# A change to a kernel

A Trainium2 kernel in raw Bass. Each change is traced through the code before it is run; then its result is given, and at the end why.

## The inputs

From the reference program:

~~~python
kernel_name = 'mk_xattn_ffn_d2_seqx_r8_758b27'
~~~

The reference program's inputs, by name, type and shape:

~~~text
x: float32 [32, 64, 512]
ctx_4096: float32 [32, 64, 512]
L0_ffn_lora_A: float32 [8, 16, 512]
L0_ffn_lora_B: float32 [8, 512, 16]
L0_ffn_W: float32 [512, 512]
L0_ffn_bias: float32 [512]
L0_ffn_lora_weights: float32 [8]
L1_xattn_Wq: float32 [512, 512]
L1_xattn_bq: float32 [512]
L1_xattn_Wk: float32 [512, 128]
L1_xattn_bk: float32 [128]
L1_xattn_Wv: float32 [512, 128]
L1_xattn_bv: float32 [128]
L1_xattn_Wo: float32 [512, 512]
L1_xattn_bo: float32 [512]
L1_ffn_gate_w: float32 [512, 8]
L1_ffn_up_w: float32 [512, 1024]
L1_ffn_down_w: float32 [1024, 512]
L1_ffn_fc1_w: float32 [512, 256]
L1_ffn_fc2_w: float32 [256, 512]
L1_ffn_expert_w: float32 [256, 256]
L1_ffn_ln_gamma: float32 [512]
L1_ffn_ln_beta: float32 [512]
~~~

## The kernel

This version passes the check below. Parts that the changes do not touch are left out, as marked.

~~~python
from contextlib import ExitStack
import concourse.bass as bass
import numpy as np
from concourse import mybir
ALU = mybir.AluOpType
ACT = mybir.ActivationFunctionType
AX = mybir.AxisListType
F32 = mybir.dt.float32
F32R = mybir.dt.float32r
BF16 = mybir.dt.bfloat16
P = 128
BATCHES, SEQ, D = 32, 64, 512
TOKENS = BATCHES * SEQ
NT = TOKENS // P
DC = D // P
# ... lines 16 to 18 left out
NKV, GROUPS, HD = 8, 4, 16
# ... lines 20 to 22 left out
INNER, LAT, EXPERTS = 1024, 256, 8
IC = INNER // P
# ... lines 25 to 59 left out
def constants():
# ... lines 61 to 63 left out
    for b in range(2):
        rows = slice(SEQ * b, SEQ * b + SEQ)
# ... lines 66 to 82 left out
def wait(eng, sem, value):
    if not (isinstance(value, int) and value <= 0):
        eng.wait_ge(sem, value)
def build(nc, x, ctx_in, ctx_tr, lora_a, lora_bt, w0_t, b0, lora_w, wq, bq, wk, bk, wv, bv, wo, bo,
# ... lines 87 to 92 left out
    with ExitStack() as ctx:
        def sb(name, shape, dt=F32, stack=ctx):
            return stack.enter_context(nc.sbuf_tensor(name, shape, dt))
        def sem(name):
            return ctx.enter_context(nc.semaphore(name))
# ... lines 98 to 100 left out
        wide = ctx.enter_context(nc.psum_tensor("wide", [P, 1024], F32))
        bank = [ps_a[:, 0:512], ps_a[:, 512:1024], ps_b[:, 0:512], ps_b[:, 512:1024],
                singles[0][:], singles[1][:], wide[:, 0:512], wide[:, 512:1024]]
        small = sb("small", [P, SEL0 - FIRST])
        ident = small[:, IDENT0 - FIRST:IDENT0 - FIRST + P]
# ... lines 106 to 124 left out
        up_h, up_l = sb("up_h", [P, DC * INNER], F32R), sb("up_l", [P, DC * INNER], F32R)
# ... lines 126 to 159 left out
        prod2 = one("prod2", [P, 2, 2, D])
        x_res = one("x_res", [P, D])
        xn2 = one("xn2", [P, D])
        blank = xn2
        bn1, mv1, va1, rs1 = one("bn1", [P, 6]), one("mv1", [P, 2]), one("va1", [P, 1]), one("rs1", [P, 1])
        nm1, nb1, nm2, nb2 = (one(n, [P, 1]) for n in ("nm1", "nb1", "nm2", "nb2"))
        bn2, mv2, va2, rs2 = one("bn2", [P, 6]), one("mv2", [P, 2]), one("va2", [P, 1]), one("rs2", [P, 1])
        pass1.close()
        x3b, x3c = sb("x3b", [P, D]), sb("x3c", [P, D])
        t4_h, t4_l = sb("t4_h", [P, D], F32R), sb("t4_l", [P, D], F32R)
        ht_h, ht_l = sb("ht_h", [P, D], F32R), sb("ht_l", [P, D], F32R)
        down_h, down_l, down_raw = [None] * 2, [None] * 2, [None] * 2
        def down_weight(c):
            down_h[c] = sb(f"down_h{c}", [P, DC * D], F32R)
            with ExitStack() as tmp:
                down_raw[c] = sb(f"down_raw{c}", [P, DC * D], stack=tmp)
            down_l[c] = sb(f"down_l{c}", [P, DC * D], F32R)
        down_weight(1)
        x3, xn4 = sb("x3", [P, D]), sb("xn4", [P, D])
        k_pairs = xn4[0:GUARD].rearrange("r (p n) -> r p n", p=PAIRS)
        down_weight(0)
        qt_h, qt_l = sb("qt_h", [P, D], F32R), sb("qt_l", [P, D], F32R)
        qt_b = sb("qt_b", [P, 2, GROUPS, SEQ], BF16)
        kt_h, kt_l = sb("kt_h", [P, P], F32R), sb("kt_l", [P, P], F32R)
        k_stack = sb("k_stack", [P, PAIRS, 2, P], F32R)
        q_stack = sb("q_stack", [P, PAIRS, D], F32R)
        kbd_b = sb("kbd_b", [P, 2, PART * SEQ], BF16)
        gmax = sb("gmax", [P, 2, 2, 2, PART])
        probs = sb("probs", [P, 2, PAIRS, GROUPS * SEQ])
        with ExitStack() as tmp:
            y = sb("y", [P, GROUPS, 2, SEQ], stack=tmp)
        y_l = sb("y_l", [P, D], F32R)
        y_flat = y[:].rearrange("p g b q -> p (g b q)")
        y_h = sb("y_h", [P, D], F32R)
        x2_res = sb("x2_res", [P, D])
        lg, rw = sb("lg", [P, TOP]), sb("rw", [P, 1])
        stage2 = sb("stage2", [P, INNER + 2 * D])
        act2, routed, z = stage2[:, 0:INNER], stage2[:, INNER:INNER + D], stage2[:, INNER + D:]
        bn4, mv4, va4, rs4 = (sb(n, [P, w]) for n, w in (("bn4", 6), ("mv4", 2), ("va4", 1), ("rs4", 1)))
        bn5, mv5, va5, rs5 = (sb(n, [P, w]) for n, w in (("bn5", 6), ("mv5", 2), ("va5", 1), ("rs5", 1)))
        SEMS = """down_in down_hi down_lo vbd_zero
            tile_loaded ctx2_loaded res2_loaded out_stored
            bn3_s mv3_s va3_s rs3_s xn3_s bn4_s mv4_s va4_s rs4_s xn4_s bn5_s mv5_s va5_s rs5_s zn_s
            ct_hi ct_lo kv_ps kv_s qx_ps qx_hi qx_lo qy_ps q_s
# ... lines 204 to 210 stand in the diff
            nm1_s nb1_s nm2_s nb2_s x_loaded ctx_loaded res_loaded bn1_s mv1_s va1_s rs1_s xn1_s
            q_ps qf_s k_ps prod_s v_ps vf_s vsw_s corr_ps tops_s shift_s exp_s rep_s sum_s inv_s sub_s wgt_s
            wt_ps wt_s wf_ps prod2_s o_ps x1_s bn2_s mv2_s va2_s rs2_s xn2_s
            xt_ps xt_s xt_lo ffn_ps x2_raw x2_res x2_s x2_stored x2_odd_stored""".split()
        S = {name: sem(name) for name in SEMS}
        x2_stored = (S["x2_stored"], S["x2_odd_stored"])
        block = ctx.enter_context(nc.Block())
        def cols(w, c, n):
            return w[:, c * n:(c + 1) * n]
        def rows(dram, t):
            return dram[bass.ts(t, P), :]
        LEAD = 3
        def pass1_loop(body, peeled=lambda i: None):
            for i in range(-LEAD, NT):
                body(i)
                peeled(i)
        LORA_BANK, MERGE_BANK, EF_BANK = (6, 7, 5, 6), (4, 6, 7, 4), (3, 4)
        LAST = NT - 1
        def live(t):
            return not isinstance(t, int) or 0 <= t < NT
        LEAD2 = 4
        MOVES = 16 * 2 * PAIRS
        EARLY = NT - 2
        def early(i, later=0):
            return isinstance(i, int) and i == EARLY + later
        def final(t):
            return isinstance(t, int) and t == NT - 1
        def closing(i):
            return isinstance(i, int) and i == NT - 2
        def short(t):
            return isinstance(t, int) and t >= NT - 2
        def opening(i):
            return isinstance(i, int) and i == -1
        def act_of(t):
            return probs[:, 0].rearrange("p a b -> p (a b)") if final(t) else act2
        def routed_of(t):
            return probs[:, 1, 0:2].rearrange("p a b -> p (a b)") if isinstance(t, int) and t == NT - 2 else routed
        def z_of(t):
# ... lines 249 to 256 stand in the diff
            return bank[4 if isinstance(t, int) and t == 0 else 5]
        def xt_bank(t):
            return bank[3 if t == LAST else 5]
        def layer_bank(t):
            return bank[5 if t == LAST else 7]
        def capped(n, t):
            return n * (min(max(t, 0), NT) if isinstance(t, int) else t)
        def pass2_loop(eng, body, turn_one, turn_two):
            turn_one()
            turn_two()
            for i in range(3 - LEAD2, 2):
                body(i)
            with eng.Fori(2, NT - LEAD2) as i:
                body(i)
            for i in range(NT - LEAD2, NT + 1):
                body(i)
        wo_v = wo.rearrange("h d g n -> (h d) g n")
        up_v = up_w.rearrange("(c p) n -> p c n", p=P)
        down_v = down_w.rearrange("(c p) n -> p c n", p=P)
        wq_v = wq.rearrange("(c p) n -> p c n", p=P)
        two = [s[:].rearrange("p (c n) -> p c n", c=2) for s in stage]
        four = [s[:].rearrange("p (c n) -> p c n", c=4) for s in stage]
        wk_v, wv_v = wk.rearrange("(c p) n -> p c n", p=P), wv.rearrange("(c p) n -> p c n", p=P)
        PIECES = []
        for n in range(2):
            PIECES.append(([(two[n], wq_v[:, 2 * n:2 * n + 2, :])], wq_h, wq_l, n))
        PIECES.append(([(four[0][:, :, 0:KVW], wk_v), (four[0][:, :, KVW:2 * KVW], wv_v)], wkv_h, wkv_l, 0))
        for n in range(2):
            PIECES.append(([(two[1 - n], wo_v[:, 2 * n:2 * n + 2, :])], wo_h, wo_l, n))
        for n in range(DC):
            PIECES.append(([(stage[(n + 1) % 2][:], up_v[:, n, :])], up_h, up_l, n))
        FIRST_UP = 5
        stage_in = (S["stage_in"], S["stage_odd_in"])
        LANDED = [16 * sum(len(PIECES[m][0]) for m in range(n % 2, n + 1, 2)) for n in range(len(PIECES))]
        def piece_of(i):
            return i - 1 if 0 <= i - 1 < len(PIECES) else None
        @block.sync
        def _(sp):
            sp.dma_start(small[:], small_in[:, FIRST:SEL0]).then_inc(S["const_in"], 16)
            sp.dma_start(x_in[:], rows(x_rows, 0)).then_inc(S["x_loaded"], 16)
            sp.dma_start(dft[:], dft_in).then_inc(S["dft_loaded"], 16)
            sp.dma_start(ctx_t[:], rows(ctx_rows, 0)).then_inc(S["ctx_loaded"], 16)
            sp.dma_start(first[:], small_in[:, 0:FIRST]).then_inc(S["first_in"], 16)
# ... lines 300 to 307 left out
            def load2(t):
                if live(t):
                    if isinstance(t, int) and t < 2:
                        sp.wait_ge(x2_stored[t], 16)
                        sp.wait_ge(S["xn1_s"], NT)
                        sp.wait_ge(S["v_ps"], NT)
# ... lines 314 to 353 left out
            def stacked(t):
                if live(t):
                    wait(sp, S["s_ps"], 2 * t)
                    sp.wait_ge(S["qt_hi"], t + 1)
                    for part in range(2):
                        for p in range(PAIRS):
                            sp.dma_start(q_stack[STACK * part:STACK * (part + 1), p, :].bitcast(F32),
# ... lines 361 to 372 left out
            def turn_one():
# ... lines 374 to 376 left out
                sp.wait_ge(S["x1_s"], NT)
                residual(0)
                load2(2)
                sp.wait_ge(S["xt_ps"], NT)
                down_load(0)
                store(LAST - 1)
            def turn_two():
                stacked(1)
                store(LAST)
                for stored in x2_stored:
                    sp.wait_ge(stored, 8 * NT)
                sp.wait_ge(S["rt_ps"], DC)
                down_load(1)
            def body2(i):
# ... lines 391 to 394 left out
                if live(t):
                    sp.wait_ge(S["o_s"], t + 1)
                    sp.dma_start(rows(out_rows, t), z_of(t)).then_inc(S["out_stored"], 16)
            pass2_loop(sp, body2, turn_one, turn_two)
            sp.wait_ge(S["out_stored"], 16 * NT)
        @block.scalar
        def _(act):
            def stack(out, halves, parts):
                for part in parts:
                    for p in range(PAIRS):
                        last = act.activation(out[STACK * part:STACK * (part + 1), p, :],
                                              halves[STACK * p:STACK * (p + 1), :].bitcast(F32), ACT.Copy)
                return last
            def context_high(t):
                if live(t):
                    act.wait_ge(S["ctx2_loaded"], 16 * (t + 1))
                    wait(act, S["kv_ps"], t)
                    act.activation(ct_h[:], ctx2[:], ACT.Copy).then_inc(S["ct_hi"], 1)
            def query_high(t):
                if live(t):
                    act.wait_ge(S["qx_ps"], t + 1)
                    wait(act, S["qy_ps"], t)
                    act.activation(xt_h[:], turned_bank(t), ACT.Copy).then_inc(S["qx_hi"], 1)
            def layer_in(t):
                if live(t):
                    act.wait_ge(S["xt_ps"], t + 1)
                    wait(act, S["ffn_ps"], t)
                    act.activation(x1t_h[:], xt_bank(t), ACT.Copy)
                    wait(act, S["xt_lo"], t)
                    act.activation(x1t[:], xt_bank(t), ACT.Copy).then_inc(S["xt_s"], 1)
            def layer_out(t):
                if live(t):
                    act.wait_ge(S["ffn_ps"], t + 1)
                    wait(act, x2_stored[t % 2], 16 * (t // 2))
                    act.activation(x2s[t % 2][:], layer_bank(t), ACT.Copy).then_inc(S["x2_raw"], 1)
            def experts_out(c):
                act.wait_ge(S["ef_ps"], c + 1)
                act.activation(ex_fc2[:, c, :], bank[EF_BANK[c]], ACT.Copy).then_inc(S["ef_ready"], 1)
# ... lines 433 to 437 left out
            def turned_high(t):
                if live(t):
                    act.wait_ge(S["qkt_ps"], t + 1)
                    wait(act, S["kbd_s"], 3 * t)
                    act.activation(kt_h[:], bank[1][:, 0:P], ACT.Copy).then_inc(S["kt_hi"], 1)
                    wait(act, S["qt_lo"], t)
                    wait(act, S["qs_s"], MOVES * t)
                    act.activation(qt_h[:], bank[0], ACT.Copy).then_inc(S["qt_hi"], 1)
                    wait(act, S["g_ps"], 2 * t)
                    act.activation(qt_b[:].rearrange("p b g q -> p g b q"),
                                   bank[0].rearrange("p (g b q) -> p g b q", g=GROUPS, b=2), ACT.Copy
                                   ).then_inc(S["qt_bs"], 1)
            def body(i):
                t = i + 2
                if live(t):
                    act.wait_ge(S["q_ps"], t + 1)
                    wait(act, S["prod_s"], t)
                    act.activation(qf[:], ps_a[:], ACT.Copy).then_inc(S["qf_s"], 1)
                layer_in(i - 1)
                if i == -2:
                    act.wait_ge(S["lora_in"], 16 * 3)
                    act.activation(coef_scaled[:], coef[:], ACT.Copy, scale=float(LORA_SCALE)).then_inc(S["coef_ready"], 1)
                    act.wait_ge(S["coef_ready"], 1)
                    act.activation(b_t[:], b_raw[:], ACT.Copy, scale=coef_scaled[:]).then_inc(S["bt_ready"], 1)
                if i == -1:
                    for c in range(DC):
                        act.wait_ge(S["w0_add"], c + 1)
                        act.activation(w0_h[:, c, 0:D], w0_sum[:, c, :], ACT.Copy).then_inc(S["w0_hi"], 1)
                n = piece_of(i)
                if n is not None:
                    hi, part = PIECES[n][1], PIECES[n][3]
# ... lines 469 to 472 left out
                    act.activation(cols(hi, part, PIECE), stage[n % 2][:], ACT.Copy).then_inc(S["stage_hi"], 1)
# ... lines 474 to 476 left out
                if live(t):
                    act.wait_ge(S["wt_ps"], t + 1)
                    wait(act, S["wf_ps"], t)
                    act.activation(wt[:], bank[5], ACT.Copy).then_inc(S["wt_s"], 1)
# ... lines 481 to 486 left out
                if live(t):
# ... lines 488 to 490 left out
                    act.activation(v[:, 0].rearrange("p b n -> p (b n)"), ps_b[:], ACT.Copy).then_inc(S["vf_s"], 1)
# ... lines 492 to 499 left out
                if live(t):
                    act.activation(v[0:SEQ, 1].rearrange("p b n -> p (b n)"), ps_b[SEQ:P, :], ACT.Copy)
                    act.activation(v[SEQ:P, 1].rearrange("p b n -> p (b n)"), ps_b[0:SEQ, :], ACT.Copy
# ... lines 503 to 507 left out
            def peeled(i):
                if i == -1:
                    act.wait_ge(S["gate_in"], 16)
                    act.activation(rt_h[:, :, D:], gate_raw[:], ACT.Copy).then_inc(S["gate_split"], 1)
# ... lines 512 to 519 left out
            def y_high(t):
                if live(t):
                    act.wait_ge(S["y_s"], 2 * t + 2)
                    wait(act, S["wo_ps"], t)
                    act.activation(y_h[:], y_flat, ACT.Copy).then_inc(S["y_hi"], 1)
# ... lines 525 to 529 left out
            def guard_rows(t):
                if live(t):
                    act.wait_ge(S["gmt_ps"], t + 1)
                    wait(act, S["s_ps"], 2 * t)
                    act.wait_ge(S["sel_s"], 3)
                    for p in range(PAIRS):
                        last = act.activation(q_stack[GUARD:GUARD + NKV, p, :], bank[1][0:NKV, :],
                                              ACT.Copy, scale=-1.0)
                    last.then_inc(S["ngm_s"], 1)
            def weights_of(t, b):
                if live(t):
                    act.wait_ge(S["s_ps"], 2 * t + b + 1)
                    if b == 0:
                        wait(act, S["pv_ps"], 2 * t)
                    act.activation(probs[:, b].rearrange("p a b -> p (a b)"), wide[:], ACT.Exp, scale=HD ** -0.5
                                   ).then_inc(S["probs_s"], 1)
            def down_high(c):
                act.wait_ge(S["down_in"], 16 * (c + 1))
                act.activation(down_h[c][:], down_raw[c][:], ACT.Copy).then_inc(S["down_hi"], 1)
            def merged_high(c):
                act.wait_ge(S["rt_ps"], c + 1)
                act.activation(rt_h[:, c, 0:D], bank[MERGE_BANK[c]], ACT.Copy).then_inc(S["rt_hi"], 1)
            def turn_one():
                context_high(1)
                second_norm(LAST)
                layer_out(LAST - 1)
                keys_stacked(0)
                experts_out(1)
                query_high(1)
                layer_in(LAST)
                guard_rows(0)
                weights_of(0, 0)
                weights_of(0, 1)
            def turn_two():
                turned_high(1)
                layer_out(LAST)
                merged_high(0)
                context_high(2)
                keys_stacked(1)
                y_high(0)
                merged_high(1)
                merged_high(2)
                queries_stacked(1)
                merged_high(3)
                guard_rows(1)
                query_high(2)
                weights_of(1, 0)
# ... lines 577 to 586 stand in the diff
                    act.wait_ge(S["t4_ps"], t + 1)
                    wait(act, S["rt_out_ps"], 2 * t)
                    act.activation(t4_h[:], bank[4], ACT.Copy).then_inc(S["t4_hi"], 1)
                turned_high(i + 3)
                t = i
                if live(t) and not final(t):
                    hidden_high(t, 0)
                if live(t):
                    wait(act, S["o_s"], t)
                    act.wait_ge(S["x3b_s"], t + 1)
                    act.activation(x3c[:], x3b[:], ACT.Copy).then_inc(S["x3c_s"], 1)
                context_high(i + 4)
# ... lines 599 to 613 stand in the diff
                    guard_rows(2)
                    query_high(3)
                    down_high(1)
                else:
                    query_high(i + 4)
                    guard_rows(i + 3)
                weights_of(i + 3, 0)
                t = i + 1
                if live(t):
                    act.wait_ge(S["rt_out_ps"], 2 * t + 2)
                    wait(act, S["kv_s"], capped(1, t + 4))
                    act.wait_ge(S["rw_s"], t + 1)
                    wait(act, *((S["pv_ps"], 2 * NT) if isinstance(t, int) and t == NT - 2 else
                                (S["z_s"], t - 1 if final(t) else t)))
                    act.activation(routed_of(t)[:, HALF:], bank[4][:, 0:HALF], ACT.Copy, scale=rw[:])
                    act.activation(routed_of(t)[:, 0:HALF], bank[2][:, HALF:], ACT.Copy, scale=rw[:]
                                   ).then_inc(S["routed_s"], 1)
                if closing(i):
                    hidden_high(NT - 1, 1)
                weights_of(i + 3, 1)
            pass2_loop(act, body2, turn_one, turn_two)
        @block.gpsimd
        def _(pool):
            def rstd(t, mv, var, rs, n):
                pool.wait_ge(S[f"mv{n}_s"], t + 1)
                pool.tensor_tensor(var[:], mv[:, 1:2], eps, ALU.add).then_inc(S[f"va{n}_s"], 1)
                pool.wait_ge(S[f"va{n}_s"], t + 1)
                pool.tensor_tensor(rs[:], var[:], half, ALU.pow).then_inc(S[f"rs{n}_s"], 1)
            def normaliser(t, mv, var, rs, nm, nb, n):
                rstd(t, mv, var, rs, n)
                pool.tensor_tensor(nm[:], mv[:, 0:1], minus, ALU.mult).then_inc(S[f"nm{n}_s"], 1)
                pool.wait_ge(S[f"rs{n}_s"], t + 1)
                pool.wait_ge(S[f"nm{n}_s"], t + 1)
                pool.tensor_tensor(nb[:], nm[:], rs[:], ALU.mult).then_inc(S[f"nb{n}_s"], 1)
            def layer_low(t):
                if live(t):
                    pool.wait_ge(S["xt_s"], t + 1)
                    wait(pool, S["ffn_ps"], t)
                    pool.tensor_tensor(x1t_l[:], x1t[:], x1t_h[:].bitcast(F32), ALU.subtract).then_inc(S["xt_lo"], 1)
            def layer_sum(t):
                if live(t):
                    x2_t = x2s[t % 2]
                    pool.wait_ge(S["x2_raw"], t + 1)
                    pool.tensor_tensor(x2_t[:], x2_t[:], x1[t % 3][:], ALU.add).then_inc(S["x2_res"], 1)
# ... lines 658 to 660 left out
            def body(i):
                t = i + 1
                if live(t):
# ... lines 664 to 666 left out
                    pool.tensor_tensor(wgt[:], weight[:, :, 0:SEQ], kept_not[:], ALU.subtract).then_inc(S["sub_s"], 1)
# ... lines 668 to 684 left out
                if i == -1:
                    for c in range(DC):
                        pool.wait_ge(S["w0_hi"], c + 1)
                        pool.tensor_tensor(w0_l[:, c, 0:D], w0_sum[:, c, :], w0_h[:, c, 0:D].bitcast(F32), ALU.subtract
# ... lines 689 to 692 left out
                if n is not None:
                    hi, lo, part = PIECES[n][1:]
                    pool.wait_ge(S["stage_hi"], n + 1)
                    pool.tensor_tensor(cols(lo, part, PIECE), stage[n % 2][:], cols(hi, part, PIECE).bitcast(F32), ALU.subtract
# ... lines 697 to 709 left out
            def y_low(t):
                if live(t):
                    pool.wait_ge(S["y_hi"], t + 1)
                    wait(pool, S["wo_ps"], t)
                    pool.tensor_tensor(y_l[:], y_flat, y_h[:].bitcast(F32),
                                       ALU.subtract).then_inc(S["y_lo"], 1)
# ... lines 716 to 748 left out
            def body2(i):
                t = i - 1
                if live(t) and not short(t):
                    pool.wait_ge(S["zn_s"], t + 1)
                    pool.tensor_tensor(z[:], z[:], gamma_all[:], ALU.mult).then_inc(S["zg_s"], 1)
                    pool.wait_ge(S["zg_s"], t + 1)
                    pool.wait_ge(S["x3c_s"], t + 1)
                    pool.tensor_tensor(z[:], z[:], x3c[:], ALU.add).then_inc(S["o_s"], 1)
# ... lines 757 to 769 left out
                if live(t):
                    pool.wait_ge(S["relu_s"], 2 * t + 2)
                    pool.tensor_tensor(act_of(t), act_of(t), act_of(t), ALU.mult).then_inc(S["h_s"], 1)
# ... lines 773 to 776 left out
        def wait_alone(eng, sem, value, done, times):
            value = value if isinstance(value, int) else eng.snap(eng.to_reg(value))
            eng.wait_ge(done, times)
            wait(eng, sem, value)
        @block.vector
        def _(dve):
# ... lines 783 to 785 left out
            def context_low(t):
                if live(t):
                    dve.wait_ge(S["ct_hi"], t + 1)
                    wait(dve, S["kv_ps"], t)
                    dve.tensor_tensor(ct_l[:], ctx2[:], ct_h[:].bitcast(F32), ALU.subtract
# ... lines 791 to 795 left out
            def normalised(t):
                if live(t):
                    dve.wait_ge(S["rs3_s"], t + 1)
                    dve.tensor_scalar(xn3[:], xn3[:], mv3[:, 0:1], rs3[:], ALU.subtract, ALU.mult
                                      ).then_inc(S["xn3_s"], 1)
            def keys_values(t):
                if live(t):
# ... lines 803 to 808 left out
                    dve.tensor_tensor(xt_l[:], turned_bank(t), xt_h[:].bitcast(F32), ALU.subtract
                                      ).then_inc(S["qx_lo"], 1)
# ... lines 811 to 818 left out
            def body(i):
# ... lines 820 to 840 left out
                if early(i, 1):
                    dve.wait_ge(S["vbd_zero"], 2)
                    dve.wait_ge(S["prod2_s"], NT)
# ... lines 844 to 872 left out
                if live(t):
# ... lines 874 to 881 left out
                    dve.tensor_tensor(weight[:, :, 0:SEQ], corr, best.to_broadcast([P, 2 * DC, SEQ]), ALU.subtract)
                    dve.tensor_tensor(weight[:, :, SEQ:], m8[:], best.to_broadcast([P, 2 * DC, TOP]), ALU.subtract
# ... lines 884 to 894 left out
            def peeled(i):
# ... lines 896 to 901 left out
                if i == -1:
                    dve.wait_ge(S["gate_split"], 1)
                    dve.tensor_tensor(rt_l[:, :, D:], gate_raw[:], rt_h[:, :, D:].bitcast(F32), ALU.subtract
                                      ).then_inc(S["gate_split"], 1)
            pass1_loop(body, peeled)
            def merged_low(c):
                dve.wait_ge(S["rt_hi"], c + 1)
                dve.tensor_tensor(rt_l[:, c, 0:D], bank[MERGE_BANK[c]], rt_h[:, c, 0:D].bitcast(F32), ALU.subtract
# ... lines 910 to 919 left out
            def keys_low(t):
                if live(t):
                    dve.wait_ge(S["kt_hi"], t + 1)
                    wait(dve, S["kbd_s"], 3 * t)
                    dve.tensor_tensor(kt_l[:], bank[1][:, 0:P], kt_h[:].bitcast(F32), ALU.subtract).then_inc(S["kt_lo"], 1)
            def queries_low(t):
                if live(t):
# ... lines 927 to 930 left out
                    dve.tensor_tensor(qt_l[:], bank[0], qt_h[:].bitcast(F32), ALU.subtract).then_inc(S["qt_lo"], 1)
            def attended(t):
                if live(t):
                    wait(dve, S["wo_ps"], t)
                    for b in range(2):
                        part = bank[2 + b].rearrange("p (n g q) -> p n g q", n=2, g=GROUPS)
                        dve.wait_ge(S["pv_ps"], 2 * t + b + 1)
                        dve.reciprocal(y[:, :, b, :], part[:, 1]).then_inc(S["den_s"], 1)
                        dve.wait_ge(S["den_s"], 2 * t + b + 1)
                        dve.tensor_tensor(y[:, :, b, :], part[:, 0], y[:, :, b, :], ALU.mult).then_inc(S["y_s"], 1)
# ... lines 941 to 950 left out
            def third_norm(t):
                if live(t):
                    dve.wait_ge(S["rs4_s"], t + 1)
                    wait(dve, S["t4_ps"], t)
                    dve.tensor_scalar(xn4[:], x3[:], mv4[:, 0:1], rs4[:], ALU.subtract, ALU.mult
                                      ).then_inc(S["xn4_s"], 1)
            def values(t):
                if live(t):
                    wait(dve, S["pv_ps"], 2 * t)
                    dve.wait_ge(S["kv_s"], t + 1)
                    for b in range(2):
                        for h in range(2):
                            v = kv_sb[SEQ * b:SEQ * (b + 1), KVW:2 * KVW].rearrange("k (p h d) -> k p h d", p=PAIRS, h=2)
                            last = dve.tensor_copy(vbd[SEQ * h:SEQ * (h + 1), b, :, h, :], v[:, :, h, :])
                    last.then_inc(S["vbd_s"], 1)
            def down_low(c):
                dve.wait_ge(S["down_hi"], c + 1)
                dve.tensor_tensor(down_l[c][:], down_raw[c][:], down_h[c][:].bitcast(F32), ALU.subtract
                                  ).then_inc(S["down_lo"], 1)
            def turn_one():
                keys_low(0)
                queries_low(0)
                values(0)
                context_low(1)
                maxima(0, 0)
                normalised(1)
                maxima(0, 1)
                keys_values(1)
                queries(1)
            def turn_two():
                keys_low(1)
                queries_low(1)
                attended(0)
                merged_low(0)
                maxima(1, 0)
                context_low(2)
                merged_low(1)
                maxima(1, 1)
                normalised(2)
                merged_low(2)
                third(0)
                values(1)
                keys_values(2)
                merged_low(3)
                third_norm(0)
                queries(2)
            def hidden_low(t, part):
                dve.wait_ge(S["ht_hi"], 2 * t + part + 1)
# ... lines 999 to 1005 stand in the diff
                    dve.tensor_scalar(z[:], z[:], mv5[:, 0:1], rs5[:], ALU.subtract, ALU.mult).then_inc(S["zn_s"], 1)
            def body2(i):
                t = i + 1
                if live(t):
                    dve.wait_ge(S["t4_hi"], t + 1)
                    wait(dve, S["rt_out_ps"], 2 * t)
                    dve.tensor_tensor(t4_l[:], bank[4], t4_h[:].bitcast(F32), ALU.subtract).then_inc(S["t4_lo"], 1)
                if closing(i):
                    last_norm(i - 1)
                keys_low(i + 3)
                queries_low(i + 3)
                t = i
                if live(t) and not final(t):
                    hidden_low(t, 0)
                attended(i + 2)
                if opening(i):
                    down_low(0)
                t = i + 1
                if live(t):
                    wait_alone(dve, S["rt_out_ps"], 2 * t + 1, S["x_loaded"], 16)
                    dve.max(lg[:], bank[4][:, HALF:HALF + EXPERTS]).then_inc(S["top_s"], 1)
                    dve.wait_ge(S["top_s"], t + 1)
                    wait(dve, S["routed_s"], t)
                    dve.tensor_tensor(rw[:], lg[:, 0:1], lg[:, 1:2], ALU.add).then_inc(S["rw_s"], 1)
                maxima(i + 3, 0)
                context_low(i + 4)
                if isinstance(i, int) and i < 0:
                    third(i + 2)
                    normalised(i + 4)
                else:
                    normalised(i + 4)
                    third(i + 2)
                maxima(i + 3, 1)
                t = i
                if live(t) and not final(t):
                    hidden_low(t, 1)
                if closing(i):
                    hidden_low(NT - 1, 0)
                    hidden_low(NT - 1, 1)
                third_norm(i + 2)
                values(i + 3)
                keys_values(i + 4)
                if opening(i):
                    down_low(1)
                t = i
                if live(t):
                    dve.wait_ge(S["dn_ps"], 2 * t + 2)
                    dve.wait_ge(S["routed_s"], t + 1)
                    if not final(t):
                        wait(dve, S["out_stored"], 16 * t)
                    dve.tensor_tensor(z_of(t), down_bank(t), routed_of(t), ALU.add).then_inc(S["z_s"], 1)
                    dve.wait_ge(S["z_s"], t + 1)
# ... lines 1058 to 1062 left out
                if short(t) and live(t):
                    dve.wait_ge(S["mv5_s"], t + 1)
                    dve.scalar_tensor_tensor(z_of(t), z_of(t), mv5[:, 0:1], gamma_all[:], ALU.subtract, ALU.mult
# ... lines 1066 to 1069 left out
                    dve.scalar_tensor_tensor(z_of(t), z_of(t), rs5[:], x3c[:], ALU.mult, ALU.add).then_inc(S["o_s"], 1)
                elif not closing(i + 1):
# ... lines 1072 to 1074 left out
        def _(pe):
            def split_product(out_ps, w_hi, w_lo, m_hi, m_lo, start, stop):
                pe.matmul(out_ps, w_hi, m_hi, start=start, stop=False)
                pe.matmul(out_ps, w_hi, m_lo, start=False, stop=False)
                return pe.matmul(out_ps, w_lo, m_hi, start=False, stop=stop)
# ... lines 1080 to 1085 left out
            def products_kv(t):
                if live(t):
                    pe.wait_ge(S["ct_lo"], t + 1)
                    wait(pe, S["x3_s"], t - 1)
                    for c in range(DC):
                        last = split_product(bank[2][:, 0:2 * KVW], cols(ct_h, c, P), cols(ct_l, c, P),
                                             cols(wkv_h, c, 2 * KVW), cols(wkv_l, c, 2 * KVW), c == 0, c == DC - 1)
                    last.then_inc(S["kv_ps"], 1)
            def turned_norm(t):
                if live(t):
                    pe.wait_ge(S["xn3_s"], t + 1)
                    wait(pe, S["ht_lo"], 2 * (t - 3))
                    for c in range(DC):
                        last = pe.transpose(cols(turned_bank(t), c, P), cols(xn3, c, P), ident)
                    last.then_inc(S["qx_ps"], 1)
            def queries(t):
                if live(t):
                    pe.wait_ge(S["qx_lo"], t + 1)
                    wait(pe, S["gmax_s"], 4 * t)
                    for c in range(DC):
                        last = split_product(bank[0], cols(xt_h, c, P), cols(xt_l, c, P),
                                             cols(wq_h, c, D), cols(wq_l, c, D), c == 0, c == DC - 1)
# ... lines 1108 to 1111 left out
            def transform(out_ps, col, src):
                for b in range(2):
                    k = slice(SEQ * b, SEQ * (b + 1))
                    last = pe.matmul(out_ps[:, D * b:D * (b + 1)], dft[k, col:col + P], src[k, :], start=True, stop=True)
                return last
            def layer(t):
                if live(t):
# ... lines 1119 to 1122 left out
                    for c in range(DC):
                        last = split_product(layer_bank(t), cols(x1t_h, c, P), cols(x1t_l, c, P), w0_h[:, c, 0:D], w0_l[:, c, 0:D],
                                             c == 0, c == DC - 1)
                    last.then_inc(S["ffn_ps"], 1)
            def turned_layer(t):
                if live(t):
                    pe.wait_ge(S["xn2_s"], t + 1)
                    wait(pe, S["wt_s"], min(t + 2, NT))
                    for c in range(DC):
                        last = pe.transpose(cols(xt_bank(t), c, P), cols(xn2, c, P), ident)
                    last.then_inc(S["xt_ps"], 1)
            def experts(c):
                pe.wait_ge(S["merge_in"], 48)
                pe.wait_ge(S["vsw_s"], NT)
# ... lines 1137 to 1140 left out
            def turned_queries(t):
                if live(t):
# ... lines 1143 to 1145 left out
                    for g in range(GROUPS):
                        pe.transpose(cols(bank[0], g, P), cols(q_sb, g, P), ident)
                    pe.transpose(bank[1][:, 0:P], kv_sb[:, 0:KVW], ident).then_inc(S["qkt_ps"], 1)
            def body(i):
# ... lines 1150 to 1169 left out
                if live(t):
                    pe.wait_ge(S["prod_s"], t + 1)
                    wait(pe, S["shift_s"], t)
                    for c in range(DC):
                        for b in range(2):
                            k = slice(P * c + SEQ * b, P * c + SEQ * (b + 1))
# ... lines 1176 to 1178 left out
                if live(t):
# ... lines 1180 to 1183 left out
                    for c in range(DC):
                        last = pe.transpose(cols(bank[5], c, P), wgt[:, 2 * c:2 * c + 2, :].rearrange("p b s -> p (b s)"),
                                            ident)
# ... lines 1187 to 1195 left out
                if live(t):
                    pe.wait_ge(S["wt_s"], t + 1)
                    wait(pe, S["qf_s"], min(t + 2, NT))
# ... lines 1199 to 1204 left out
            def peeled(i):
                if i == -2:
                    pe.wait_ge(S["bt_ready"], 1)
                    for c in range(DC):
                        if c == 3:
                            pe.wait_ge(S["w0_add"], 1)
                        pe.matmul(bank[LORA_BANK[c]], cols(a_raw, c, P), b_t[:], start=True, stop=True
# ... lines 1212 to 1219 left out
            def routed_part(t, lo, hi, out_ps):
                for c in range(DC):
                    last = split_product(out_ps[:, 0:hi - lo], cols(t4_h, c, P), cols(t4_l, c, P),
                                         rt_h[:, c, lo:hi], rt_l[:, c, lo:hi], c == 0, c == DC - 1)
                last.then_inc(S["rt_out_ps"], 1)
            def spin(n):
                for _ in range(n):
                    pe.matmul(bank[6], cols(wq_h, 0, P), cols(wq_h, 0, D), start=True, stop=True)
            def turn(i):
                return i if isinstance(i, int) else None
            def attend(t):
                if live(t):
                    pe.wait_ge(S["vbd_s"], t + 1)
                    wait(pe, S["kv_s"], capped(1, t + 2))
                    wait(pe, S["z_s"], t - 2)
                    for b in range(2):
# ... lines 1236 to 1241 left out
                        last.then_inc(S["pv_ps"], 1)
            def rough_scores(t, b):
                if live(t):
# ... lines 1245 to 1251 left out
                    for n in range(2):
                        for r in range(2):
                            k = slice(SEQ * r, SEQ * (r + 1))
# ... lines 1255 to 1258 left out
            def output(t):
                if live(t):
                    pe.wait_ge(S["y_lo"], t + 1)
                    for g in range(GROUPS):
                        last = split_product(bank[2], cols(y_h, g, P), cols(y_l, g, P),
                                             cols(wo_h, g, D), cols(wo_l, g, D), g == 0, g == GROUPS - 1)
                    last.then_inc(S["wo_ps"], 1)
            def turned_maxima(t):
                if live(t):
                    pe.wait_ge(S["gmax_s"], 4 * t + 4)
                    turned = bank[1][0:NKV].rearrange("h (g b q) -> h b g q", g=GROUPS, b=2)
                    for b in range(2):
                        for n in range(2):
                            last = pe.transpose(turned[:, b, 2 * n:2 * n + 2, :],
                                                gmax[:, b, n].rearrange("p r h -> p (r h)"), ident)
                    last.then_inc(S["gmt_ps"], 1)
            def scores(t, b):
                if live(t):
# ... lines 1277 to 1280 left out
                        if isinstance(t, int) and t == 0:
                            pe.wait_ge(S["ql0_s"], 16 * PAIRS)
                        wait(pe, S["ql_s"], t)
                        pe.wait_ge(S["ngm_s"], t + 1)
                        wait(pe, S["relu_s"], 2 * (t - 1))
                    else:
                        pe.wait_ge(S["probs_s"], 2 * t + 1)
                    for p in range(PAIRS):
                        last = pe.matmul(wide[:, 256 * p:256 * (p + 1)], k_stack[:, p, b, :],
                                         q_stack[:, p, :].rearrange("r (g b q) -> r g b q", g=GROUPS, b=2)[:, :, b, :],
                                         start=True, stop=True)
                    last.then_inc(S["s_ps"], 1)
            def turn_one():
                rough_scores(0, 0)
                experts(1)
                products_kv(1)
                rough_scores(0, 1)
                turned_norm(1)
                pe.wait_ge(S["ef_ready"], 1)
                turned_layer(LAST)
                turned_maxima(0)
                queries(1)
                pe.wait_ge(S["x1_s"], NT)
                pe.wait_ge(S["x2_raw"], LAST)
                scores(0, 0)
                layer(LAST)
                scores(0, 1)
            def turn_two():
                turned_queries(1)
                pe.wait_ge(S["ef_ready"], 2)
                merge(0)
                attend(0)
                rough_scores(1, 0)
                merge(1)
                merge(2)
                rough_scores(1, 1)
                pe.wait_ge(S["rt_lo"], 1)
                merge(3)
                output(0)
                turned_maxima(1)
                products_kv(2)
                pe.wait_ge(S["x2_raw"], NT)
                turned_norm(2)
                pe.wait_ge(S["rt_lo"], 3)
# ... lines 1325 to 1337 stand in the diff
                    pe.wait_ge(S["down_lo"], part + 1)
                high, low = ht_of(t, part)
                for c in range(DC):
                    done = split_product(down_bank(t), cols(high, c, P), cols(low, c, P),
                                         cols(down_h[part], c, D), cols(down_l[part], c, D),
                                         part == 0 and c == 0, part == 1 and c == DC - 1)
                done.then_inc(S["dn_ps"], 1)
            def body2(i):
                t = i + 1
                if live(t):
                    pe.wait_ge(S["xn4_s"], t + 1)
                    wait(pe, S["routed_s"], t)
                    if isinstance(t, int) and t == 0:
                        pe.wait_ge(S["rt_lo"], DC)
                    for c in range(DC):
# ... lines 1353 to 1372 stand in the diff
                if live(t) and not final(t):
# ... lines 1374 to 1382 stand in the diff
                    wait(pe, S["x3_s"], capped(1, t + 2))
                    routed_part(t, 0, HALF, bank[2][:, HALF:])
                if opening(i):
                    turned_maxima(2)
                    keys_values(3)
# ... lines 1388 to 1400 stand in the diff
                queries(i + 4)
                scores(i + 3, 1)
            pass2_loop(pe, body2, turn_one, turn_two)
_INS = ["x", "ctx_4096", "ctx_turned", "L0_ffn_lora_A", "L0_ffn_lora_B", "L0_ffn_W", "L0_ffn_bias", "L0_ffn_lora_weights",
        "L1_xattn_Wq", "L1_xattn_bq", "L1_xattn_Wk", "L1_xattn_bk", "L1_xattn_Wv", "L1_xattn_bv",
        "L1_xattn_Wo", "L1_xattn_bo", "L1_ffn_gate_w", "L1_ffn_up_w", "L1_ffn_down_w", "L1_ffn_fc1_w",
        "L1_ffn_fc2_w", "L1_ffn_expert_w", "L1_ffn_ln_gamma", "L1_ffn_ln_beta"]
def kernel(**inputs):
    import numpy as _np
    import concourse.bacc as _bacc
    from concourse import mybir as _mybir
    from concourse.bass_utils import run_bass_kernel_spmd as _run
    nc = _bacc.Bacc("TRN2", target_bir_lowering=False, num_devices=1)
    arrays, args = {}, []
    dft, small = constants()
    laid = dict(inputs)
    laid["ctx_turned"] = _np.asarray(inputs["ctx_4096"]).reshape(NT, P, DC, P).transpose(0, 3, 2, 1)
    laid["L1_xattn_Wo"] = _np.asarray(inputs["L1_xattn_Wo"]).reshape(NKV, GROUPS, HD, D).transpose(0, 2, 1, 3)
    laid["L0_ffn_lora_A"] = _np.asarray(inputs["L0_ffn_lora_A"]).reshape(ADAPT * RANK, D)
    laid["L0_ffn_lora_B"] = _np.asarray(inputs["L0_ffn_lora_B"]).transpose(0, 2, 1).reshape(ADAPT * RANK, D)
    laid["L0_ffn_lora_weights"] = _np.repeat(_np.asarray(inputs["L0_ffn_lora_weights"]), RANK)[:, None]
    laid["L0_ffn_W"] = _np.asarray(inputs["L0_ffn_W"]).T
    laid["L1_ffn_fc1_w"] = _np.asarray(inputs["L1_ffn_fc1_w"]).T
    laid["L1_ffn_expert_w"] = _np.asarray(inputs["L1_ffn_expert_w"]).T
    named = [(name, _np.ascontiguousarray(laid[name])) for name in _INS] + [("dft", dft), ("small", small)]
    for name, a in named:
        arrays[f"in_{name}"] = a
        args.append(nc.dram_tensor(f"in_{name}", a.shape, _mybir.dt.from_np(a.dtype), kind="ExternalInput").ap())
    out = nc.dram_tensor("out", (BATCHES, SEQ, D), _mybir.dt.float32, kind="ExternalOutput").ap()
    build(nc, *args, out)
    return _run(nc, [arrays], core_ids=[0]).results[0]["out"]
~~~

## The check

Each version is built for the chip and then run in the instruction-level simulator with its race detector on. The run must end, and the outputs must be finite and agree with the reference within bounds. A version can fail by a data race, a semaphore race, a deadlock, NaN or inf, wrong values, a read of memory that it has not written, or a refusal by the build. The simulator fills memory that was never written with NaN and refuses most reads of bytes that still belong to an earlier tile. The race detector takes semaphore waits and drains, with what follows from them, as order. Queue order serves between TensorE's matmuls and transposes, except in the row-tile case below; on another engine it does not order a compute instruction's write after an earlier compute instruction's read, whatever the distance. It also counts as data races, when nothing orders them, two engines on one PSUM bank and 32-partition quadrant, reads included; two matmuls from different row tiles of one tiling mode into one bank and quadrant; and two Pool instructions in which different Q7 cores both read or both write the same 16 partitions, the cores being counted from each operand's start partition. A wait on an engine's compute instruction covers its earlier compute instructions. Most reads of SBUF or PSUM bytes last written under another tensor's name are refused, padding included.

## Change 1, to the kernel above

~~~diff
--- before.py
+++ after.py
@@ -204,7 +204,7 @@
             sel_in sel_s qs_s ql_s ql0_s kp_s qkt_ps kt_hi kt_lo qt_hi qt_lo qt_bs kbd_s vbd_s g_ps gmax_s gmt_ps ngm_s s_ps probs_s
             pv_ps den_s y_s y_hi y_lo wo_ps x2b_s x3_s x3b_s x3c_s
             t4_ps t4_hi t4_lo u_ps relu_s h_s top_s rw_s rt_out_ps routed_s
-            ht_ps ht_hi ht_lo dn_ps z_s zg_s o_s
+            ht_hi ht_lo dn_ps z_s zg_s o_s
             blank_s const_in dft_loaded first_in merge_in lora_in w0_in gate_in bcast_in stage_in stage_odd_in gate_split
             coef_ready bt_ready ef_ps ef_ready w0_ps w0_add w0_hi w0_lo rt_ps rt_hi rt_lo
             stage_hi stage_lo
@@ -249,8 +249,6 @@
             return probs[:, 1, 2:4].rearrange("p a b -> p (a b)") if final(t) else z
         def ht_of(t, part):
             return (q_stack[:, 2 * part, :], q_stack[:, 2 * part + 1, :]) if final(t) else (ht_h[:], ht_l[:])
-        def ht_bank(t, part):
-            return bank[part if final(t) else 5]
         def down_bank(t):
             return bank[6 if final(t) else 3]
         def turned_bank(t):
@@ -577,10 +575,10 @@
                 down_high(0)
                 weights_of(1, 1)
             def hidden_high(t, part):
-                act.wait_ge(S["ht_ps"], 2 * t + part + 1)
+                act.wait_ge(S["h_s"], t + 1)
                 if not final(t):
                     wait(act, S["dn_ps"], 2 * t + part)
-                act.activation(ht_of(t, part)[0], ht_bank(t, part), ACT.Copy).then_inc(S["ht_hi"], 1)
+                act.activation(ht_of(t, part)[0], act_of(t)[:, D * part:D * (part + 1)], ACT.Copy).then_inc(S["ht_hi"], 1)
             def body2(i):
                 t = i + 1
                 if live(t):
@@ -599,15 +597,15 @@
                 keys_stacked(i + 3)
                 y_high(i + 2)
                 queries_stacked(i + 3)
-                t = i + 1
-                if live(t):
-                    wait(act, *((S["pv_ps"], 2 * NT) if final(t) else (S["ht_ps"], 2 * t)))
+                t = i
+                if live(t) and not final(t):
+                    hidden_high(t, 1)
+                t = i + 1
+                if live(t):
+                    wait(act, *((S["pv_ps"], 2 * NT) if final(t) else (S["ht_lo"], 2 * t)))
                     for c in range(2):
                         act.wait_ge(S["u_ps"], 2 * t + c + 1)
                         act.activation(act_of(t)[:, c * D:(c + 1) * D], bank[6 + c], ACT.Relu).then_inc(S["relu_s"], 1)
-                t = i
-                if live(t) and not final(t):
-                    hidden_high(t, 1)
                 if closing(i):
                     hidden_high(NT - 1, 0)
                 if opening(i):
@@ -999,7 +997,7 @@
                 if not final(t):
                     wait(dve, S["dn_ps"], 2 * t + part)
                 high, low = ht_of(t, part)
-                dve.tensor_tensor(low, ht_bank(t, part), high.bitcast(F32), ALU.subtract).then_inc(S["ht_lo"], 1)
+                dve.tensor_tensor(low, act_of(t)[:, D * part:D * (part + 1)], high.bitcast(F32), ALU.subtract).then_inc(S["ht_lo"], 1)
             def last_norm(t):
                 if live(t):
                     dve.wait_ge(S["rs5_s"], t + 1)
@@ -1325,13 +1323,6 @@
                 scores(1, 0)
                 queries(2)
                 scores(1, 1)
-            def turned_hidden(t, part):
-                pe.wait_ge(S["h_s"], t + 1)
-                if not final(t):
-                    wait(pe, S["qx_lo"], capped(1, t + 4))
-                for c in range(DC):
-                    done = pe.transpose(cols(ht_bank(t, part), c, P), cols(act_of(t), DC * part + c, P), ident)
-                done.then_inc(S["ht_ps"], 1)
             def down(t, part):
                 pe.wait_ge(S["ht_lo"], 2 * t + part + 1)
                 if isinstance(t, int) and t == 0:
@@ -1353,20 +1344,18 @@
                         last = pe.transpose(cols(bank[4], c, P), cols(xn4, c, P), ident)
                     last.then_inc(S["t4_ps"], 1)
                 turned_queries(i + 3)
-                t = i
-                if live(t) and not final(t):
-                    turned_hidden(t, 0)
                 attend(i + 2)
                 t = i + 1
                 if live(t):
                     pe.wait_ge(S["t4_lo"], t + 1)
                     wait(pe, S["probs_s"], capped(2, t + 2))
-                    for n in range(2):
+                    for n in range(IC):
                         for c in range(DC):
-                            w = slice(INNER * c + D * n, INNER * c + D * (n + 1))
-                            last = split_product(bank[6 + n], cols(t4_h, c, P), cols(t4_l, c, P),
-                                                 up_h[:, w], up_l[:, w], c == 0, c == DC - 1)
-                        last.then_inc(S["u_ps"], 1)
+                            w = slice(INNER * c + P * n, INNER * c + P * (n + 1))
+                            last = split_product(wide[:, P * n:P * (n + 1)], up_h[:, w], up_l[:, w],
+                                                 cols(t4_h, c, P), cols(t4_l, c, P), c == 0, c == DC - 1)
+                        if n % DC == DC - 1:
+                            last.then_inc(S["u_ps"], 1)
                     routed_part(t, HALF, D + EXPERTS, bank[4])
                 rough_scores(i + 3, 0)
                 t = i
@@ -1374,9 +1363,6 @@
                     wait(pe, S["y_s"], capped(2, t + 3))
                     down(t, 0)
                 output(i + 2)
-                t = i
-                if live(t) and not final(t):
-                    turned_hidden(t, 1)
                 rough_scores(i + 3, 1)
                 t = i + 1
                 if live(t):
@@ -1388,13 +1374,10 @@
                 else:
                     keys_values(i + 4)
                     turned_maxima(i + 3)
-                if closing(i):
-                    turned_hidden(NT - 1, 0)
                 t = i
                 if live(t) and not final(t):
                     down(t, 1)
                 if closing(i):
-                    turned_hidden(NT - 1, 1)
                     down(NT - 1, 0)
                     down(NT - 1, 1)
                 scores(i + 3, 0)
~~~

### Trace

1. Hunks in order.
   - The semaphore list loses `ht_ps`.
   - `ht_bank` (bank 5, or banks 0 and 1 for the final tile) goes.
   - ACT `hidden_high` waits on `h_s` and reads `act_of(t)` in SBUF.
   - ACT `body2` moves `hidden_high(t, 1)` ahead of the Relu. The Relu's guard becomes `ht_lo >= 2 * t`.
   - DVE `hidden_low` reads `act_of(t)`.
   - PE `turned_hidden` goes, with its `h_s` and `qx_lo` waits.
   - PE's up product becomes `IC` = 8 groups of 128 columns in `wide`, with operands exchanged.
   - The calls to `turned_hidden` go, the closing ones included.

2. Values of the up product. `split_product` issues `pe.matmul(out_ps, w_hi, m_hi...)`, giving lhsT.T @ rhs.
   - Before, lhsT was the t4 chunk [128 of D, 128 tokens] and rhs was 512 up columns, so the output was [tokens, 512].
   - Now lhsT is `up_h[:, INNER*c + P*n : ...]`, [128 of D, 128 inner], and rhs is the t4 chunk. The output is [128 inner, 128 tokens] at `wide[:, P*n:P*(n+1)]`.
   - This is the transposed hidden chunk n. Relu and the square are elementwise, so they commute with the transpose.
   - `act_of(t)[:, D*part : D*(part+1)]` holds chunks 4·part to 4·part+3. `down` takes `cols(high, c, P)` against `cols(down_h[part], c, D)`, the same chunk order.
   - The three split terms are hi·hi, hi·lo and lo·hi either way. The values hold.

3. Accumulation in one bank. Groups n = 0..3 lie in bank 6 and 4..7 in bank 7, each starting at `c == 0`. Does the start of group 1 spoil group 0? The Trainium skill's PSUM page says that a first matmul clears bits over the bank, not data, and that only an unfinished group is harmed. Group 0 has ended at `c == DC - 1`, so its data stays. `u_ps` rises at n = 3 and n = 7, two per tile, which matches `2 * t + c + 1`. At the first increment bank 6 is complete, and PE is then in bank 7 while ACT reads bank 6, so the banks stay apart.

4. Reads of `act_of(t)`. Pool squares in place after `relu_s >= 2t+2` and raises `h_s`; ACT waits for `h_s >= t+1`. DVE waits for `ht_hi >= 2t+part+1`, raised by an ACT instruction behind that wait, so Pool's write is ordered for it too. Both DVE inputs are SBUF starting at partition 0. Outputs remain F32R tiles, so the matmul operands keep their dtype.

5. Overwriting `act2`. Relu for tile t = i+1 waits for `ht_lo >= 2(i+1)`. At i = 0 that is 2: `hidden_low(0, 0)` and `hidden_low(0, 1)` are done, each behind its own `ht_hi`. ACT's own reads are therefore complete as well, and so is Pool's square. At i = -1 the value is 0 and the helper skips it, with no earlier tile to protect. At i = 5 the value is 12, tiles 0 to 5. For the final tile the destination is `probs[:, 0]`, guarded by `pv_ps >= 2 * NT` as before.

6. Overwriting `ht_h`/`ht_l`. ACT and DVE still wait for `dn_ps >= 2t+part` before tile t's part. The final tile uses four distinct `q_stack` slices. Does losing the PE transpose unprotect `q_stack` from `scores(NT-1, ...)`? ACT's own `pv_ps >= 2 * NT` precedes the writes. `attend(NT-1)` at i = NT-3 follows `scores(NT-1)` at i = NT-4 on PE, so the wait covers those reads. DVE's writes follow `ht_hi`. Ordered.

7. The lost `qx_lo` wait. `turned_norm(t)` writes bank 5, which ACT and DVE read for tile t-1. Its printed waits are `xn3_s` and `ht_lo >= 2(t-3)`. Is the previous read covered? PE's `queries(t-1)` waits for `qx_lo >= t`, and it stands in the previous body, or in `turn_two` for t = 3. That is exactly the count needed, and DVE's subtraction uses `xt_h`, so ACT's copy precedes it. Closed by `pe.wait_ge(S["qx_lo"], t + 1)` in `queries`.

8. `wide` reuse. The up product waits for `probs_s >= 2(t+2)` as before. `scores(i+3, 0)` waits for `relu_s >= 2(i+2)`, so both banks are read. Final `down` into bank 6 waits for `ht_lo`, hence `ht_hi`, `h_s` and both Relus.

9. Deadlock through the new order. Relu(i+1) now needs `hidden_low(i, 1)`.
   - That needs `hidden_high(i, 1)`, which needs `dn_ps >= 2i+1` from PE's `down(i, 0)`. In front of it on PE are the up product, `routed_part` into bank 4 and `rough_scores(i+3, 0)`.
   - Do the rough scores need this Relu through `wide`? `queries` waits on `gmax_s` before bank 0 and `turned_maxima` before bank 1, so they appear to sit in banks 0 and 1; their own lines are left out.
   - On DVE, `maxima(i+3, 1)` precedes `hidden_low(i, 1)` and needs `rough_scores(i+3, 1)`, behind `output(i+2)` and its `y_lo`. The old Relu waited for a transpose behind `output(i+2)` too, so Pool's `y_low` already had to come before its square.

10. One further DVE predecessor is `normalised(i+4)`, which needs Pool's `rs3_s`. If Pool issued that after the square of i+1, a cycle would close. Pool's lines around the square are left out, so that order is not visible and nothing printed shows such a cycle. `third_norm(i+2)`, which needs `rs4_s`, stands behind `hidden_low(i, 1)` and adds nothing.

11. The end, i = NT-2. ACT runs `hidden_high(NT-2, 1)`, then the final Relu, then `hidden_high(NT-1, 0)` on `h_s >= NT`. DVE runs `hidden_low(NT-2, 1)`, then both final parts. PE runs `down(NT-2, 1)`, then both final downs. ACT's routed copy before the last `hidden_high` needs `rt_out_ps`, `rw_s` and `z_s >= NT-2`, the last from an earlier body. `rw_s` stands earlier on DVE. The chain advances.

12. Forecast: a pass. The riskiest new access is the Relu over `act2` while ACT and DVE read it, closed by `(S["ht_lo"], 2 * t)` together with the moved `hidden_high(t, 1)`. The remaining doubt is a hang through Pool's unseen order.

Verdict before the run: it passes the check (chance of passing: 77 in 100).

### Result

The version passed the check. It also gave the right result on a Trainium2 chip.

## Why change 1 passed

A near version deadlocked:

~~~text
DeadlockException: Deadlock detected!
simulate(): machine quiescent with 25 timeline(s) still parked — deadlock:
  core 0 I-1054: parked on SemWait { wait: SyncWait { sync_type: semaphore, id: 173, ant_name: Some("ht_lo"), wait_mode: sem_ge_imm, wait_value: Some(2), wait_reg: None }, receive_overhead_ns: 4 }
  core 0 I-2012: parked on SemWait { wait: SyncWait { sync_type: semaphore, id: 166, ant_name: Some("relu_s"), wait_mode: sem_ge_imm, wait_value: Some(4), wait_reg: None }, receive_overhead_ns: 35 }
[cut]
~~~

From that version to this one:

~~~diff
--- before.py
+++ after.py
@@ -598,4 +598,7 @@
                 y_high(i + 2)
                 queries_stacked(i + 3)
+                t = i
+                if live(t) and not final(t):
+                    hidden_high(t, 1)
                 t = i + 1
                 if live(t):
@@ -604,7 +607,4 @@
                         act.wait_ge(S["u_ps"], 2 * t + c + 1)
                         act.activation(act_of(t)[:, c * D:(c + 1) * D], bank[6 + c], ACT.Relu).then_inc(S["relu_s"], 1)
-                t = i
-                if live(t) and not final(t):
-                    hidden_high(t, 1)
                 if closing(i):
                     hidden_high(NT - 1, 0)
~~~

The easiest place to break is ACT's `body2`, where the Relu overwrites `act2` after waiting for `ht_lo` at `2 * t`, with t = i + 1. At i = 0 it needs 2. The second count comes from `hidden_low(0, 1)` on DVE, which waits for `ht_hi` at 2, and that is raised by `hidden_high(0, 1)` on ACT itself.

In this version `hidden_high(t, 1)` stands before the Relu, so ACT has issued its part. That call needs `dn_ps` at 1, from `down(0, 0)` on PE, which does not need the Relu of tile 1. DVE can then finish and the Relu starts.

In the near version the call stood after the Relu. ACT waited for a count that only its own later instruction could bring about: a cycle in program order, which follows from the code. The message shows a wait on `ht_lo` for 2, likely this Relu, though `down(0, 1)` waits for the same value. The wait on `relu_s` for 4 is likely Pool's square of tile 1, which needs the missing Relu; `scores(3, 0)` waits for the same value but stands on PE behind `down(0, 1)`, which cannot start.

The guard also keeps the data right: `ht_lo` at 2 means both DVE reads of `act2` are done, and each follows ACT's own read.

The trace in hindsight. Step 9 decided it, with step 5: the Relu needs `hidden_low(i, 1)`, which needs `hidden_high(i, 1)`, which now comes first on ACT and needs only `dn_ps` at 2i+1 beyond the `h_s` that `hidden_high(i, 0)` already waited for.

Step 8 is false in one number: "waits for `probs_s >= 2(t+2)`". The code has `capped(2, t + 2)`, so at the last tile, t = 15, the value is 32, where the quoted formula gives 34.

Step 9 guessed that the rough scores sit in banks 0 and 1 and that `maxima` needs them; those lines are left out. Step 10 left open whether Pool issues the square before what `normalised(i + 4)` needs. The pass settles that no such cycle stops the simulated run, and the chip run ended with the right result.

To carry over. When a wait for a buffer's readers replaces a wait on another engine, follow the awaited semaphore back through its producers; if the chain returns to the waiting engine, that instruction must stand earlier in its queue.
